# A change to a kernel

A Trainium2 kernel in raw Bass. Each change is traced through the code before it is run; then its result is given, and at the end why.

## The inputs

From the reference program:

~~~python
kernel_name = 'mk_prb_d1_jaxref_r8_1775c2'
~~~

The reference program's inputs, by name, type and shape:

~~~text
L0_attn_hidden_states: float32 [8, 256, 128]
L0_attn_Wq: float32 [128, 128]
L0_attn_Wf: float32 [128, 128]
L0_attn_Wi: float32 [128, 128]
L0_attn_g_weight: float32 [128]
L0_attn_Wo: float32 [128, 128]
L0_ffn_centroids: float32 [8, 128]
L0_ffn_Wp: float32 [128, 128]
L0_ffn_bp: float32 [128]
L0_ffn_W1: float32 [8, 128, 512]
L0_ffn_b1: float32 [8, 512]
L0_ffn_W2: float32 [8, 512, 128]
L0_ffn_b2: float32 [8, 128]
~~~

## The kernel

This version passes the check below. Parts that the changes do not touch are left out, as marked.

~~~python
from contextlib import ExitStack
import numpy as np
import concourse.bass as bass
from concourse import mybir
F32 = mybir.dt.float32
F32R = mybir.dt.float32r
BF16 = mybir.dt.bfloat16
I32 = mybir.dt.int32
U32 = mybir.dt.uint32
ALU = mybir.AluOpType
ACT = mybir.ActivationFunctionType
AX = mybir.AxisListType
P = 128
def gla_and_routed_experts(
    nc: bass.Bass,
    x_in: bass.AP,
    wq_in: bass.AP,
    wf_in: bass.AP,
    wi_in: bass.AP,
    gw_in: bass.AP,
    wo_in: bass.AP,
    cent_in: bass.AP,
# ... lines 23 to 29 left out
):
    BATCH, T, D = x_in.shape
    H = 8
    DK = D // H
    E, _, F = w1_in.shape
    N = BATCH * T
    NB = N // P
    GB = 2
    G = BATCH // GB
    GT = GB * T
    BPG = GT // P
    TOPK = 2
    PAIRS = TOPK * NB
    TILES = (N * TOPK + E * (P - 1)) // P
    FC = F // P
    BANK = 512
    TP = T + 2
    QUAD = 4
    QUADS = DK // QUAD
    STEPS = G * DK
    LN_EPS = RMS_EPS = 1e-5
    MAX_NORM, BALL_EPS, NORM_CAP = 0.95, 1e-7, 0.99
    ARG_MIN = float(np.float32(1.0) + np.float32(BALL_EPS))
    FAR = 1e30
    RSQRT_GUESS = float(0x5F3759DF)
    NEWTON = 3
    WARM = 8
    QSCALE = float(DK) ** -0.5
    ROWS_OUT = TOPK * N
    SH = P.bit_length() - 1
    assert D == P and GB == 2 and GT == BANK and F == BANK and TILES == 39 and DK * H == D and N & (N - 1) == 0
    STATES = 4
    PRODUCTS = 2 * QUAD
    SPREADS = 8
    LAG = 6
    XRS = 6
    XTS = 3
    W1S = 8
    HGS = 3
    YBS = 4
    PER_TILE = 2 * FC + 1
    UNITS_OF_STEPS, STEPS_OF_UNITS = 20, 3
    FIRST_STEP = 4
    UNITS = (TILES + 1) * PER_TILE
    SUMS_AT = (7, 9, 11, 13)
    VALUES_AT = (9, 11, 13, 15)
    DIAGONALS_FROM = 20
    DV_ROW = 576
    xn_dram = nc.dram_tensor("normalised_rows", (N, D), F32).ap()
    dv_dram = nc.dram_tensor("value_differences", (G, P, DV_ROW), F32).ap()
    ys_dram = nc.dram_tensor("expert_rows_out", (ROWS_OUT, D), F32).ap()
    with ExitStack() as ctx:
        def sb(name, shape, dt=F32):
            return ctx.enter_context(nc.sbuf_tensor(name, shape, dt))
        def sem(name):
            return ctx.enter_context(nc.semaphore(name))
        banks = ctx.enter_context(nc.psum_tensor("banks", [P, 8, BANK], F32))
        bank = [banks[:, i, :] for i in range(8)]
        differences = banks[:, 2:4, :].rearrange("p b t -> p (b t)")[:, BANK - TP:BANK + TP]
        turned_rows = [bank[i][:, 0:P] for i in range(2)]
        expert_out = [bank[2 + i][:, 0:P] for i in range(2)]
        first_out = [bank[6 + i] for i in range(2)]
        added, projected_out = bank[4], bank[5]
        norm2_ps = projected_out[:, 0:BPG]
        x_sb = sb("x_sb", [P, NB, D])
        acc = x_sb
        xn = sb("xn", [P, NB, D])
# ... lines 97 to 119 left out
        b2 = sb("b2", [P, E, D])
        warm = sb("warm", [P, 1])
        ident = sb("ident", [P, P])
        centre = sb("centre", [P, P])
        turn_q = sb("turn_q", [P, P])
        ones = sb("ones", [P, P])
        before = sb("before", [P, P])
        head_of = sb("head_of", [P, H])
        head_ones = sb("head_ones", [P, D])
        gather = sb("gather", [P, QUADS, QUAD * H])
# ... lines 130 to 136 left out
        q_t = sb("q_t", [P, G, GT])
        x_t = q_t
        gate = sb("gate", [P, BATCH, TP])
        v_t = sb("v_t", [P, G, GT])
        dv = [sb(f"dv{i}", [P, GB, TP]) for i in range(SPREADS)]
# ... lines 142 to 147 left out
        o_sq = sb("o_sq", [P, GT])
        att = sb("att", [P, G - 1, GT])
        rms = sb("rms", [P, 3, NB])
        cent = sb("cent", [E + 1, D])
        cp_bp = sb("cp_bp", [P, E + 1])
        cp_prod = sb("cp_prod", [P, 2 * E + 1])
        zz = sb("zz", [P, NB])
# ... lines 155 to 192 left out
        y_rows = sb("y_rows", [P, TOPK, NB, D])
# ... lines 194 to 196 left out
        weigh = xn[:].rearrange("p (k n) d -> p k n d", k=TOPK)
# ... lines 198 to 202 left out
        s_b2 = sem("s_b2")
        s_wo = sem("s_wo")
        s_w2 = sem("s_w2")
        s_const = sem("s_const")
# ... lines 207 to 227 left out
        s_taken = sem("s_taken")
# ... lines 229 to 244 left out
        s_scan = sem("s_scan")
        s_qs = sem("s_qs")
        s_red = sem("s_red")
        s_qv = sem("s_qv")
        s_ot = sem("s_ot")
        s_osq = sem("s_osq")
        s_norm = sem("s_norm")
        s_att = sem("s_att")
        s_att_sb = sem("s_att_sb")
        s_mean = sem("s_mean")
        s_rms = sem("s_rms")
        s_acc = sem("s_acc")
        s_xs = [sem(f"s_xs{i}") for i in range(XRS)]
        s_b2f = sem("s_b2f")
        s_w1of = [sem(f"s_w1of{i}") for i in range(W1S)]
        s_primed = sem("s_primed")
        s_tr = sem("s_tr")
        s_xst = sem("s_xst")
        s_l1 = sem("s_l1")
        s_hg = sem("s_hg")
        s_l2 = sem("s_l2")
        s_yb = sem("s_yb")
# ... lines 267 to 269 left out
        s_fin = sem("s_fin")
# ... lines 271 to 276 left out
        def in_quads(a):
            return a.rearrange("p (c q h) -> p c q h", c=QUAD, h=H)
        def by_quad(a):
            return a.rearrange("p (h q c) -> p c q h", h=H, c=QUAD)
        def tiles_of(g):
            return slice(g * BPG, (g + 1) * BPG)
        def batches_of(g):
            return slice(g * GB, (g + 1) * GB)
        PROJ = [("d", 0, 2), ("f", 0, 4), ("d", 1, 2), ("f", 1, 5), ("d", 2, 2), ("f", 2, 6), ("d", 3, 2), ("f", 3, 4)]
        PROJ += [("q", g, (5, 6, 4, 5)[g]) for g in range(G)]
        PROJ += [("i", g, (6, 4, 5, 6)[g]) for g in range(G)]
        PROJ += [("s", g, 5) for g in range(G)]
        RC = E + 1
        bp = cp_bp[:, E:E + 1]
        Z_BANK, PER_BANK, Z_BANKS = 2, 3, 6
        def z_of(n):
            return banks[:, Z_BANK + n // PER_BANK, n % PER_BANK * (D + RC):(n % PER_BANK + 1) * (D + RC)]
        def route_columns(first, last):
            return banks[:, Z_BANK:Z_BANK + Z_BANKS - 1, 0:PER_BANK * (D + RC)].rearrange("p b (n c) -> p b n c", c=D + RC)[:, :, :, first:last]
        def channels(g):
            return xn_t[:, batches_of(g), 1:T + 1]
        def following(g):
            return xn_t[:, batches_of(g), 2:T + 2]
        def taken(kind, g):
            return 1 + [k for k, (a, b, _) in enumerate(PROJ) if (a, b) == (kind, g)][0]
        def last_in_bank(k):
            earlier = [m for m in range(k) if PROJ[m][2] == PROJ[k][2]]
            return 1 + earlier[-1] if earlier else 0
        def first_of(j):
            return j % QUAD * QUADS * H + j // QUAD * H
        def units_by(n):
            return min(max(n - FIRST_STEP + 1, 0) * UNITS_OF_STEPS // STEPS_OF_UNITS, UNITS)
        def slot_after(n):
            return -(-units_by(n) // PER_TILE)
        def second_layer_step(t):
            return [n for n in range(STEPS) if units_by(n) >= (t + 1) * PER_TILE + 2 * FC][0]
        def expert_registers(engine, name, first, last):
            regs = [engine.alloc_register(f"{name}_{t}") for t in range(first, last)]
            engine.load(regs, own[0:1, first:last])
            return [engine.snap(r, min_val=0, max_val=E - 1) for r in regs]
        EACH_LOAD = 8
        RSQRT_STEPS = 2 + 3 * NEWTON
        EARLY = G - 1
        LAST_GATHER_AT, ADD_AT, OUTPUT_AT, NORMS_AT, MEAN_AT = 1, 2, 3, 6, 8
        FINISH_EACH = 2
        BY_PE, LAST = (0, 1), (3, 2)
        made = {}
        block = ctx.enter_context(nc.Block())
        @block.gpsimd
        def _(pool):
            V = nc.gpsimd
            count = [0]
            def link(ins, name=None):
                count[0] += 1
                ins.then_inc(s_const, 1)
                pool.wait_ge(s_const, count[0])
                if name:
                    made[name] = count[0]
            link(V.memset(ones[:], 1.0), "ones")
            link(V.memset(ident[:], 0.0))
            link(V.affine_select(out=ident[:], in_=ident[:], compare_op=ALU.not_equal, fill=1.0,
                                 base=0, pattern=[[-1, P]], channel_multiplier=1), "ident")
            link(V.tensor_scalar(centre[:], ident[:], 1.0 / D, None, ALU.subtract), "centre")
            link(V.memset(xn_t[:, :, 0:1], 0.0))
            link(V.memset(xn_t[:, :, T + 1:T + 3], 0.0))
            link(V.memset(gate[:, :, 0:1], 0.0))
            link(V.memset(gate[:, :, T + 1:TP], 0.0), "edges")
# ... lines 344 to 370 left out
            def fetch_rows(t):
                if t >= XRS:
                    pool.wait_ge(s_tr, t - XRS + 1)
                V.indirect_dma_start(
                    out=xs[t % XRS][:], out_offset=None, in_=xn_dram,
                    in_offset=bass.IndirectOffsetOnAxis(ap=source[:, t:t + 1], axis=0)).then_inc(s_xs[t % XRS], 16)
# ... lines 377 to 379 left out
            def return_rows(t):
                pool.wait_ge(s_yb, t + 1)
                pool.reg_add(limit, last_row, 0)
                V.indirect_dma_start(
                    out=ys_dram, out_offset=bass.IndirectOffsetOnAxis(ap=place[:, t:t + 1], axis=0),
                    in_=yb[t % YBS], in_offset=None, bounds_check=pool.snap(limit, min_val=0, max_val=ROWS_OUT - 1),
                    oob_is_err=False).then_inc(s_ys[t % YBS], 16)
            def values(g):
                pool.wait_ge(s_taken, taken("s", g))
                V.tensor_tensor(q_v[:, g, :], q_sum[:, g, :], v_t[:, g, :], ALU.mult).then_inc(s_qv, 1)
# ... lines 390 to 419 left out
            def send_rows(g):
                sp.wait_ge(s_xn, g + 1)
                sp.dma_start(xn_rows[:, tiles_of(g), :], xn[:, tiles_of(g), :]).then_inc(s_xd, 16)
            def send_differences(g):
                sp.wait_ge(s_taken, taken("d", g))
                sp.dma_start(dv_dram[g, :, 0:GB * TP], dv_rows[g]).then_inc(s_dvs[g], 16)
            def load_differences(n):
                g, j = n // DK, n % DK
                if n % DK == 0:
                    sp.wait_ge(s_dvs[g], 16)
                if n >= SPREADS:
                    sp.wait_ge(s_scan, n - SPREADS + 1)
                sp.dma_start(dv[n % SPREADS][:].rearrange("p b t -> p (b t)"),
                             bass.AP(tensor=dv_dram.tensor, offset=(g * P + first_of(j)) * DV_ROW,
                                     ap=[[DV_ROW, H], [0, DK], [1, GB * TP]])).then_inc(s_dv[n % SPREADS], 16)
# ... lines 435 to 445 left out
            def load_w1(t, e):
                sp.dma_start(w1_of[t % W1S][:], w1_in[bass.ds(e, 1), :, :].rearrange("o d f -> (o d) f")).then_inc(s_w1of[t % W1S], 16)
# ... lines 448 to 471 left out
        def _(act):
            A = nc.scalar
# ... lines 474 to 478 left out
            def channel_raw(g):
                act.wait_ge(s_xr, g + 1)
                A.copy(x_t[:, g, :], bank[g % 2][:]).then_inc(s_xt, 1)
            def squares_of_projection(n):
                act.wait_ge(s_zp, n // PER_BANK + 1)
                A.activation(qstate[:, n // BPG, n % BPG * D:(n % BPG + 1) * D], z_of(n)[:, 0:D], ACT.Square, accum_out=zz[:, n:n + 1]).then_inc(s_zq, 1)
# ... lines 485 to 502 left out
            def normalise(g):
                for n in range(g * BPG, (g + 1) * BPG):
                    last = A.activation(xn[:, n, :], x_sb[:, n, :], ACT.Identity, bias=shift[:, n:n + 1], scale=rstd[:, n:n + 1])
                last.then_inc(s_xn, 1)
            def channel_major(g):
                act.wait_ge(s_xtp, g + 1)
                A.copy(channels(g), bank[g % 2][:].rearrange("p (b t) -> p b t", b=GB)).then_inc(s_xnt, 1)
            def take(kind, g):
                k = taken(kind, g) - 1
                b = PROJ[k][2]
                act.wait_ge(s_proj, k + 1)
                rows = bank[b][:].rearrange("p (b t) -> p b t", b=GB)
                if kind == "d":
                    A.copy(dv_rows[g], differences).then_inc(s_taken, 1)
                elif kind == "i":
                    A.copy(v_t[:, g, :], bank[b][:]).then_inc(s_taken, 1)
                elif kind == "f":
                    A.activation(gate[:, batches_of(g), 1:T + 1], rows, ACT.Sigmoid).then_inc(s_taken, 1)
                elif kind == "q":
                    A.activation(q_t[:, g, :], bank[b][:], ACT.Silu).then_inc(s_taken, 1)
                else:
                    A.copy(q_sum[:, g, :], bank[b][:]).then_inc(s_taken, 1)
# ... lines 525 to 539 left out
            take("f", 2)
            take("d", 3)
            take("f", 3)
            take("q", 0)
            take("q", 1)
            act.wait_ge(s_const, made["slots"])
            act.wait_ge(s_tile, 1)
            A.activation(told[:, 0:TILES, :], in_tile[:], ACT.Copy, scale=token_no[:, 0:1]).then_inc(s_told_a, 1)
            act.wait_ge(s_b1g, 1)
            A.copy(b1[:].rearrange("p e c -> p (e c)"), bank[1][:, 0:E * FC]).then_inc(s_b1, 1)
            A.copy(gwo_q[:], bank[1][:, P:P + D]).then_inc(s_gwo, 1)
            take("q", 2)
            take("q", 3)
            for g in range(G):
                take("i", g)
            def turned(t):
                act.wait_ge(s_tr, t + 1)
                if t >= XTS:
                    act.wait_ge(s_l1, t - XTS + 1)
                A.copy(xs_t[t % XTS][:], turned_rows[t % 2]).then_inc(s_xst, 1)
            def gelu(t, e):
                act.wait_ge(s_l1, t + 1)
                if t >= HGS:
                    act.wait_ge(s_l2, t - HGS + 1)
                for c in range(FC):
                    last = A.activation(hg[t % HGS][:, c * P:(c + 1) * P], first_out[t % 2][:, c * P:(c + 1) * P], ACT.Gelu,
                                        bias=b1[:, bass.ds(e, 1), c:c + 1].rearrange("p o c -> p (o c)"))
                last.then_inc(s_hg, 1)
            def bias(t, e):
                if t >= 2:
                    act.wait_ge(s_yb, t - 1)
                A.copy(expert_out[t % 2], b2[:, bass.ds(e, 1), :].rearrange("p o d -> p (o d)")).then_inc(s_b2f, 1)
            def expert_rows(t):
                act.wait_ge(s_l2, t + 1)
                if t >= YBS:
                    act.wait_ge(s_ys[t % YBS], 16 * (t // YBS))
                A.copy(yb[t % YBS], expert_out[t % 2]).then_inc(s_yb, 1)
            def squares(g):
                act.wait_ge(s_ot, g + 1)
                if g > 0:
                    act.wait_ge(s_norm, g)
                A.activation(o_sq[:], o_t[:], ACT.Square).then_inc(s_osq, 1)
            def attended(g):
                act.wait_ge(s_att, g + 1)
                A.copy(att[:, g, :], projected_out[:]).then_inc(s_att_sb, 1)
            def weights_on_diagonals(i):
                for k in range(TOPK):
                    A.activation(weigh[:, k, i, :], ident[:], ACT.Copy, scale=weight[:, k, i:i + 1]).then_inc(s_diag, 1)
            act.wait_ge(s_own, 1)
            act.wait_ge(s_b2, 16)
            owner = []
            def expert_of(t):
                if t == len(owner):
                    owner.extend(expert_registers(act, "b_of", t, min(t + EACH_LOAD, TILES)))
                return owner[t]
            act.wait_ge(s_primed, 1)
            bias(0, expert_of(0))
            bias(1, expert_of(1))
            turned(0)
            turned(1)
            for s in range(TILES + 1):
                for g in range(G):
                    if s == slot_after(SUMS_AT[g]):
                        take("s", g)
                for g in range(EARLY):
                    if s == slot_after((g + 1) * DK + LAST_GATHER_AT):
                        squares(g)
# ... lines 607 to 614 left out
                    gelu(s, expert_of(s))
                if s > 0:
                    expert_rows(s - 1)
                    if s + 1 < TILES:
                        bias(s + 1, expert_of(s + 1))
                if s + 2 < TILES:
                    turned(s + 2)
            for g in BY_PE:
                act.wait_ge(s_ysum, g + 1)
                A.copy(acc[:, tiles_of(g), :].rearrange("p n d -> p (n d)"), bank[g][:]).then_inc(s_fin, 1)
                act.wait_ge(s_fin, g + 1)
                act.dma_start(out_rows[:, tiles_of(g), :], acc[:, tiles_of(g), :]).then_inc(s_out_a, 16)
        @block.tensor
        def _(pe):
            M = nc.tensor
            pe.wait_ge(s_const, made["ones"])
            for _ in range(WARM):
                M.matmul(bank[6][:, 0:P], ones[:], ones[:], start=True, stop=True)
            pe.wait_ge(s_const, made["ident"])
            def turn_raw(g):
                pe.wait_ge(s_x[g], 16)
                if g >= 2:
                    pe.wait_ge(s_xt, g - 1)
                for j in range(BPG):
                    last = M.transpose(bank[g % 2][:, j * P:(j + 1) * P], x_sb[:, g * BPG + j, :], ident[:])
                last.then_inc(s_xr, 1)
            def routing_product(n):
                pe.wait_ge(s_xt, n // BPG + 1)
                ins = M.matmul(z_of(n), x_t[:, n // BPG, n % BPG * P:(n % BPG + 1) * P], wz[:], start=True, stop=True)
                if n % PER_BANK == PER_BANK - 1 or n == NB - 1:
                    ins.then_inc(s_zp, 1)
# ... lines 646 to 666 left out
            def turn_group(g):
                pe.wait_ge(s_xn, g + 1)
                pe.wait_ge(s_xt, G)
                if g >= 2:
                    pe.wait_ge(s_xnt, g - 1)
                for j in range(BPG):
                    last = M.transpose(bank[g % 2][:, j * P:(j + 1) * P], xn[:, g * BPG + j, :], ident[:])
                last.then_inc(s_xtp, 1)
            weights_of = {"i": wi_q, "f": wf, "q": wq}
            def project(kind, g):
                k = taken(kind, g) - 1
                b = PROJ[k][2]
                if last_in_bank(k):
                    pe.wait_ge(s_taken, last_in_bank(k))
                if kind == "d":
                    pe.wait_ge(s_xnt, g + 1)
                    for i in range(GB):
                        rows = xn_t[:, g * GB + i, :]
                        M.matmul(differences[:, i * TP:(i + 1) * TP], wi_q[:], rows[:, 0:TP], start=True, stop=False)
                        last = M.matmul(differences[:, i * TP:(i + 1) * TP], wi_neg[:], rows[:, 1:TP + 1], start=False, stop=True)
                    last.then_inc(s_proj, 1)
                elif kind == "s":
                    pe.wait_ge(s_taken, taken("q", g))
                    M.matmul(bank[b][:], head_ones[:], q_t[:, g, :], start=True, stop=True).then_inc(s_proj, 1)
                else:
                    M.matmul(bank[b][:], weights_of[kind][:], following(g) if kind == "i" else channels(g), start=True, stop=True).then_inc(s_proj, 1)
# ... lines 693 to 715 left out
            pe.wait_ge(s_b1in, 16)
            pe.wait_ge(s_const, made["gwo"])
            pe.wait_ge(s_xnt, G)
            M.transpose(bank[1][:, 0:E * FC], b1_rows[:], ident[0:E * FC, 0:E * FC])
            M.matmul(bank[1][:, P:P + D], turn_q[:], gwo[:], start=True, stop=True).then_inc(s_b1g, 1)
            def gather_quad(k):
                q = k % QUADS
                if q == 0 and k > 0:
                    pe.wait_ge(s_ot, k // QUADS)
                for c in range(QUAD):
                    n = k * QUAD + c
                    pe.wait_ge(s_qs, n + 1)
                    last = M.matmul(added[32 * c:32 * (c + 1), :], gather[:, q, :], qstate[:, n % PRODUCTS, :],
                                    start=(q == 0), stop=(q == QUADS - 1), tile_position=(0, 32 * c))
                last.then_inc(s_red, 1)
            def output(g):
                pe.wait_ge(s_ot, g + 1)
                if g == 0:
                    pe.wait_ge(s_taken, len(PROJ))
                else:
                    pe.wait_ge(s_att_sb, g)
                    pe.wait_ge(s_mean, g)
                for j in range(BPG):
                    last = M.matmul(projected_out[:, j * D:(j + 1) * D], o_t[:, j * P:(j + 1) * P], gwo_q[:], start=True, stop=True)
                last.then_inc(s_att, 1)
            def norms(g, ps):
                pe.wait_ge(s_osq, g + 1)
                for j in range(BPG):
                    last = M.matmul(ps[:, j:j + 1], o_sq[:, j * P:(j + 1) * P], ones[:, 0:1], start=True, stop=True)
                last.then_inc(s_norm, 1)
# ... lines 746 to 753 left out
            project("q", 3)
            for g in range(G):
                project("i", g)
            def expert_turn(t):
                if t >= 2:
                    pe.wait_ge(s_xst, t - 1)
                pe.wait_ge(s_xs[t % XRS], 16 * (t // XRS + 1))
                M.transpose(turned_rows[t % 2], xs[t % XRS][:], ident[:]).then_inc(s_tr, 1)
            def first_layer(t, c):
                if c == 0:
                    pe.wait_ge(s_w1of[t % W1S], 16 * (t // W1S + 1))
                    pe.wait_ge(s_xst, t + 1)
                    if t >= 2:
                        pe.wait_ge(s_hg, t - 1)
                ins = M.matmul(first_out[t % 2][:, c * P:(c + 1) * P], w1_of[t % W1S][:, c * P:(c + 1) * P],
                               xs_t[t % XTS][:], start=True, stop=True)
                if c == FC - 1:
                    ins.then_inc(s_l1, 1)
            def second_layer(t, e, c):
                if c == 0:
                    pe.wait_ge(s_hg, t + 1)
                    pe.wait_ge(s_b2f, t + 1)
                ins = M.matmul(expert_out[t % 2], hg[t % HGS][:, c * P:(c + 1) * P],
                               w2[:, bass.ds(e, 1), c * D:(c + 1) * D].rearrange("p o f -> p (o f)"),
                               start=False, stop=(c == FC - 1), skip_group_check=True)
                if c == FC - 1:
                    ins.then_inc(s_l2, 1)
            owner = []
            def unit(u):
                s, part = u // PER_TILE, u % PER_TILE
                if part < FC:
                    if s < TILES:
                        first_layer(s, part)
                elif part < 2 * FC:
                    if s > 0:
                        if s - 1 == len(owner):
                            owner.extend(expert_registers(pe, "w2_of", s - 1, min(s - 1 + EACH_LOAD, TILES)))
                        second_layer(s - 1, owner[s - 1], part - FC)
                elif s + 2 < TILES:
                    expert_turn(s + 2)
            pe.wait_ge(s_const, made["gather"])
            pe.wait_ge(s_const, made["head_ones"])
            for n in range(STEPS):
                if n == FIRST_STEP:
                    pe.wait_ge(s_taken, taken("i", G - 1))
                    pe.wait_ge(s_own, 1)
                    pe.wait_ge(s_b1, 1)
                    pe.wait_ge(s_w2, 16)
                    for rows in expert_out:
                        last = M.matmul(rows, ident[:], ident[:], start=True, stop=True)
                    last.then_inc(s_primed, 1)
                    expert_turn(0)
                    expert_turn(1)
                begin, end = units_by(n - 1), units_by(n)
                half = (begin + end) // 2
                for u in range(begin, half):
                    unit(u)
                if n in SUMS_AT:
                    project("s", SUMS_AT.index(n))
                if n % QUAD == 1 and n > QUAD:
                    gather_quad((n - 1) // QUAD - 1)
                if n > DK and n % DK == OUTPUT_AT:
                    pe.wait_ge(s_gwo, 1)
                    output(n // DK - 1)
                if n > DK and n % DK == NORMS_AT:
                    pe.wait_ge(s_att_sb, n // DK)
                    norms(n // DK - 1, norm2_ps)
                for u in range(half, end):
                    unit(u)
            gather_quad(STEPS // QUAD - 1)
            output(G - 1)
            norms(G - 1, added[:, 0:BPG])
            pe.wait_ge(s_diag, TOPK * BPG * len(BY_PE))
            for g in BY_PE:
                pe.wait_ge(s_acc, g + 1)
                pe.wait_ge(s_yg[g], 16 * TOPK)
                for j in range(BPG):
                    n = g * BPG + j
                    M.matmul(bank[g][:, j * D:(j + 1) * D], ident[:], acc[:, n, :], start=True, stop=False)
                    for k in range(TOPK):
                        last = M.matmul(bank[g][:, j * D:(j + 1) * D], weigh[:, k, n, :], y_rows[:, k, n, :],
                                        start=False, stop=(k == TOPK - 1))
                last.then_inc(s_ysum, 1)
        @block.vector
        def _(dve):
            V = nc.vector
            chain = [0]
            def settled(ins):
                chain[0] += 1
                ins.then_inc(s_dve, 1)
                return chain[0]
            def link(ins):
                dve.wait_ge(s_dve, settled(ins))
            def rsqrt(y, x, t):
                yield V.tensor_scalar(t.bitcast(I32), x.bitcast(I32), 1, None, ALU.logical_shift_right)
                yield V.tensor_scalar(y.bitcast(I32), t.bitcast(I32), -1.0, RSQRT_GUESS, ALU.mult, ALU.add)
                for _ in range(NEWTON):
                    yield V.tensor_tensor(t, y, y, ALU.mult)
                    yield V.scalar_tensor_tensor(out=t, in0=t, scalar=-0.5, in1=x, op0=ALU.mult, op1=ALU.mult)
                    yield V.scalar_tensor_tensor(out=y, in0=t, scalar=1.5, in1=y, op0=ALU.add, op1=ALU.mult)
# ... lines 854 to 877 left out
            def spans(first, last):
                for g in range(first, last):
                    dve.wait_ge(s_x[g], 16)
                    for n in range(g * BPG, (g + 1) * BPG):
                        yield V.bn_stats(stats[:, n, :], x_sb[:, n, :])
            def aggregate(first, last):
                for n in range(first * BPG, last * BPG):
                    ins = V.bn_aggr(mean_var[:, n, :], stats[:, n, :])
                return ins
# ... lines 887 to 910 left out
            def tok(a):
                return a[:].unsqueeze(2).to_broadcast([P, NB, E])
            def exp(a):
                return a.unsqueeze(1).to_broadcast([P, NB, E])
# ... lines 915 to 1016 left out
            def lanes(h):
                ks = slice(h * NB, (h + 1) * NB)
                V.tensor_tensor(in_lane[:, :, ks], lane[:, ks].unsqueeze(1).to_broadcast([P, P, NB]), lane_no[:, :, ks], ALU.is_equal).then_inc(s_lane, 1)
# ... lines 1020 to 1027 left out
            def places():
                dve.wait_ge(s_inv, 1)
                link(V.tensor_copy(token_of[:], bank[7][:, 0:TILES]))
                link(V.scalar_tensor_tensor(out=place_f[:], in0=bank[7][:, TILES:2 * TILES], scalar=-float(P), in1=token_of[:], op0=ALU.mult, op1=ALU.subtract))
                link(V.tensor_scalar(place[:], place_f[:], float(ROWS_OUT), None, ALU.add))
                V.tensor_scalar(source[:], place[:], N - 1, None, ALU.bitwise_and).then_inc(s_place, 1)
            def scan(n):
                g = n // DK
                dve.wait_ge(s_dv[n % SPREADS], 16 * (n // SPREADS + 1))
                dve.wait_ge(s_taken, taken("f", g))
                if n < G:
                    dve.wait_ge(s_dvs[n], 16)
                if n >= STATES:
                    dve.wait_ge(s_qs, n - STATES + 1)
                V.tensor_tensor_scan(state[n % STATES][:].rearrange("p b t -> p (b t)"),
                                     gate[:, batches_of(g), :].rearrange("p b t -> p (b t)"),
                                     dv[n % SPREADS][:].rearrange("p b t -> p (b t)"), 0.0, ALU.mult, ALU.add).then_inc(s_scan, 1)
            def times_q(n):
                g = n // DK
                dve.wait_ge(s_scan, n + 1)
                dve.wait_ge(s_taken, taken("q", g))
                if n >= PRODUCTS:
                    dve.wait_ge(s_red, n // QUAD - 1)
                V.tensor_tensor(qstate[:, n % PRODUCTS, :].rearrange("p (b t) -> p b t", b=GB), state[n % STATES][:, :, 1:T + 1],
                                q_t[:, g, :].rearrange("p (b t) -> p b t", b=GB), ALU.mult).then_inc(s_qs, 1)
            def add_up(g):
                dve.wait_ge(s_red, (g + 1) * QUADS)
                dve.wait_ge(s_qv, g + 1)
                if g > 0:
                    dve.wait_ge(s_att, g)
                    dve.wait_ge(s_osq, g)
                V.tensor_tensor(o_t[:], added[:], q_v[:, g, :], ALU.add).then_inc(s_ot, 1)
            def mean(g, ps):
                dve.wait_ge(s_norm, g + 1)
                V.tensor_scalar(rms[:, 0, tiles_of(g)], ps, 1.0 / D, RMS_EPS, ALU.mult, ALU.add).then_inc(s_mean, 1)
            def add_attention(n, rows):
                return V.scalar_tensor_tensor(out=acc[:, n, :], in0=rows, scalar=rms[:, 1, n:n + 1], in1=x_sb[:, n, :], op0=ALU.mult, op1=ALU.add)
            def roots(first, last, done):
                tiles = slice(first * BPG, last * BPG)
                dve.wait_ge(s_mean, last)
                for k, ins in enumerate(rsqrt(rms[:, 1, tiles], rms[:, 0, tiles], rms[:, 2, tiles])):
                    ins.then_inc(s_rms, 1)
                    yield
                    dve.wait_ge(s_rms, done + k + 1)
            def finish_early():
                yield from roots(0, EARLY, 0)
                dve.wait_ge(s_att_sb, EARLY)
                for g in range(EARLY):
                    for j in range(BPG):
                        ins = add_attention(g * BPG + j, att[:, g, j * D:(j + 1) * D])
                        if j == BPG - 1:
                            ins.then_inc(s_acc, 1)
                        yield
            def add_rows(g, k):
                for n in range(g * BPG, (g + 1) * BPG):
                    ins = V.scalar_tensor_tensor(out=acc[:, n, :], in0=y_rows[:, k, n, :], scalar=weight[:, k, n:n + 1],
                                                 in1=acc[:, n, :], op0=ALU.mult, op1=ALU.add)
                return ins
            finishing = finish_early()
            scan(0)
            for n in range(STEPS):
# ... lines 1089 to 1092 left out
                for half in range(2):
                    if n < DK:
                        next(of_tokens, None)
                    elif n >= EARLY * DK + MEAN_AT:
                        if n == EARLY * DK + MEAN_AT and half == 0:
                            mean(EARLY - 1, norm2_ps)
                        else:
                            for _ in range(FINISH_EACH):
                                next(finishing, None)
                    elif n % DK == MEAN_AT and half == 0:
                        mean(n // DK - 1, norm2_ps)
                    if half == 0:
                        times_q(n)
                if n > DK and n % DK == ADD_AT:
# ... lines 1107 to 1112 left out
            add_up(g)
            dve.wait_ge(s_ot, G)
            V.tensor_tensor(o_sq[:], o_t[:], o_t[:], ALU.mult).then_inc(s_osq, 1)
            link(add_rows(g, 1))
            mean(g, added[:, 0:BPG])
            for _ in roots(g, G, RSQRT_STEPS):
                pass
            dve.wait_ge(s_att, G)
            for j in range(BPG):
                ins = add_attention(g * BPG + j, projected_out[:, j * D:(j + 1) * D])
            ins.then_inc(s_last, 1)
            dve.wait_ge(s_acc, EARLY)
            for g in LAST[1:]:
                dve.wait_ge(s_yg[g], 16 * TOPK)
                link(add_rows(g, 0))
                add_rows(g, 1).then_inc(s_last, 1)
_INS = ["L0_attn_hidden_states", "L0_attn_Wq", "L0_attn_Wf", "L0_attn_Wi", "L0_attn_g_weight", "L0_attn_Wo",
        "L0_ffn_centroids", "L0_ffn_Wp", "L0_ffn_bp", "L0_ffn_W1", "L0_ffn_b1", "L0_ffn_W2", "L0_ffn_b2"]
def kernel(**inputs):
# ... lines 1132 to 1137 left out
    for name in _INS:
        a = _np.ascontiguousarray(inputs[name])
        arrays[f"in_{name}_dram"] = a
        args.append(nc.dram_tensor(f"in_{name}_dram", a.shape, _mybir.dt.from_np(a.dtype), kind="ExternalInput").ap())
    shape = inputs["L0_attn_hidden_states"].shape
    args.append(nc.dram_tensor("out_0_dram", shape, _mybir.dt.float32, kind="ExternalOutput").ap())
# ... lines 1144 to 1147 left out
~~~

## The check

Each version is built for the chip and then run in the instruction-level simulator with its race detector on. The run must end, and the outputs must be finite and agree with the reference within bounds. A version can fail by a data race, a semaphore race, a deadlock, NaN or inf, wrong values, a read of memory that it has not written, or a refusal by the build. The simulator fills memory that was never written with NaN and refuses most reads of bytes that still belong to an earlier tile. The race detector takes semaphore waits and drains, with what follows from them, as order. Queue order serves between TensorE's matmuls and transposes, except in the row-tile case below; on another engine it does not order a compute instruction's write after an earlier compute instruction's read, whatever the distance. It also counts as data races, when nothing orders them, two engines on one PSUM bank and 32-partition quadrant, reads included; two matmuls from different row tiles of one tiling mode into one bank and quadrant; and two Pool instructions in which different Q7 cores both read or both write the same 16 partitions, the cores being counted from each operand's start partition. A wait on an engine's compute instruction covers its earlier compute instructions. Most reads of SBUF or PSUM bytes last written under another tensor's name are refused, padding included.

## Change 1, to the kernel above

~~~diff
--- before.py
+++ after.py
@@ -71,7 +71,6 @@
     UNITS_OF_STEPS, STEPS_OF_UNITS = 20, 3
     FIRST_STEP = 4
     UNITS = (TILES + 1) * PER_TILE
-    SUMS_AT = (7, 9, 11, 13)
     VALUES_AT = (9, 11, 13, 15)
     DIAGONALS_FROM = 20
     DV_ROW = 576
@@ -86,11 +85,12 @@
         banks = ctx.enter_context(nc.psum_tensor("banks", [P, 8, BANK], F32))
         bank = [banks[:, i, :] for i in range(8)]
         differences = banks[:, 2:4, :].rearrange("p b t -> p (b t)")[:, BANK - TP:BANK + TP]
-        turned_rows = [bank[i][:, 0:P] for i in range(2)]
-        expert_out = [bank[2 + i][:, 0:P] for i in range(2)]
+        gate_now, q_now = differences, bank[5]
+        expert_out = [bank[i][:, 0:P] for i in range(2)]
+        turned_rows = [bank[i][:, P:2 * P] for i in range(2)]
+        norm2_ps = [bank[i][:, 2 * P:2 * P + BPG] for i in range(2)]
         first_out = [bank[6 + i] for i in range(2)]
-        added, projected_out = bank[4], bank[5]
-        norm2_ps = projected_out[:, 0:BPG]
+        added = projected_out = bank[4]
         x_sb = sb("x_sb", [P, NB, D])
         acc = x_sb
         xn = sb("xn", [P, NB, D])
@@ -123,6 +123,7 @@
         centre = sb("centre", [P, P])
         turn_q = sb("turn_q", [P, P])
         ones = sb("ones", [P, P])
+        first_row = sb("first_row", [P, P])
         before = sb("before", [P, P])
         head_of = sb("head_of", [P, H])
         head_ones = sb("head_ones", [P, D])
@@ -148,6 +149,7 @@
         o_sq = sb("o_sq", [P, GT])
         att = sb("att", [P, G - 1, GT])
         rms = sb("rms", [P, 3, NB])
+        norm2 = sb("norm2", [P, (G - 1) * BPG])
         cent = sb("cent", [E + 1, D])
         cp_bp = sb("cp_bp", [P, E + 1])
         cp_prod = sb("cp_prod", [P, 2 * E + 1])
@@ -255,9 +257,9 @@
         s_rms = sem("s_rms")
         s_acc = sem("s_acc")
         s_xs = [sem(f"s_xs{i}") for i in range(XRS)]
-        s_b2f = sem("s_b2f")
         s_w1of = [sem(f"s_w1of{i}") for i in range(W1S)]
-        s_primed = sem("s_primed")
+        s_gate = sem("s_gate")
+        s_qin = sem("s_qin")
         s_tr = sem("s_tr")
         s_xst = sem("s_xst")
         s_l1 = sem("s_l1")
@@ -283,9 +285,7 @@
         def batches_of(g):
             return slice(g * GB, (g + 1) * GB)
         PROJ = [("d", 0, 2), ("f", 0, 4), ("d", 1, 2), ("f", 1, 5), ("d", 2, 2), ("f", 2, 6), ("d", 3, 2), ("f", 3, 4)]
-        PROJ += [("q", g, (5, 6, 4, 5)[g]) for g in range(G)]
-        PROJ += [("i", g, (6, 4, 5, 6)[g]) for g in range(G)]
-        PROJ += [("s", g, 5) for g in range(G)]
+        PROJ += [(kind, g, (0, 6, 4)[(G * k + g) % 3]) for k, kind in enumerate("qis") for g in range(G)]
         RC = E + 1
         bp = cp_bp[:, E:E + 1]
         Z_BANK, PER_BANK, Z_BANKS = 2, 3, 6
@@ -310,6 +310,8 @@
             return -(-units_by(n) // PER_TILE)
         def second_layer_step(t):
             return [n for n in range(STEPS) if units_by(n) >= (t + 1) * PER_TILE + 2 * FC][0]
+        def norms_before(g):
+            return [t for t in range(TILES) if (t + 1) * PER_TILE + FC >= units_by((g + 1) * DK + NORMS_AT - 1)][0]
         def expert_registers(engine, name, first, last):
             regs = [engine.alloc_register(f"{name}_{t}") for t in range(first, last)]
             engine.load(regs, own[0:1, first:last])
@@ -317,7 +319,7 @@
         EACH_LOAD = 8
         RSQRT_STEPS = 2 + 3 * NEWTON
         EARLY = G - 1
-        LAST_GATHER_AT, ADD_AT, OUTPUT_AT, NORMS_AT, MEAN_AT = 1, 2, 3, 6, 8
+        LAST_GATHER_AT, ADD_AT, OUTPUT_AT, NORMS_AT, ROOTS_AT = 1, 2, 3, 6, 9
         FINISH_EACH = 2
         BY_PE, LAST = (0, 1), (3, 2)
         made = {}
@@ -337,6 +339,8 @@
             link(V.affine_select(out=ident[:], in_=ident[:], compare_op=ALU.not_equal, fill=1.0,
                                  base=0, pattern=[[-1, P]], channel_multiplier=1), "ident")
             link(V.tensor_scalar(centre[:], ident[:], 1.0 / D, None, ALU.subtract), "centre")
+            link(V.memset(first_row[:], 0.0))
+            link(V.memset(first_row[0:1, :], 1.0))
             link(V.memset(xn_t[:, :, 0:1], 0.0))
             link(V.memset(xn_t[:, :, T + 1:T + 3], 0.0))
             link(V.memset(gate[:, :, 0:1], 0.0))
@@ -540,7 +544,11 @@
             take("f", 2)
             take("d", 3)
             take("f", 3)
+            act.wait_ge(s_taken, taken("f", G - 1))
+            A.copy(gate_now, gate[:, batches_of(0), :].rearrange("p b t -> p (b t)")).then_inc(s_gate, 1)
             take("q", 0)
+            act.wait_ge(s_taken, taken("q", 0))
+            A.copy(q_now[:], q_t[:, 0, :]).then_inc(s_qin, 1)
             take("q", 1)
             act.wait_ge(s_const, made["slots"])
             act.wait_ge(s_tile, 1)
@@ -552,6 +560,8 @@
             take("q", 3)
             for g in range(G):
                 take("i", g)
+            for g in range(G):
+                take("s", g)
             def turned(t):
                 act.wait_ge(s_tr, t + 1)
                 if t >= XTS:
@@ -565,12 +575,11 @@
                     last = A.activation(hg[t % HGS][:, c * P:(c + 1) * P], first_out[t % 2][:, c * P:(c + 1) * P], ACT.Gelu,
                                         bias=b1[:, bass.ds(e, 1), c:c + 1].rearrange("p o c -> p (o c)"))
                 last.then_inc(s_hg, 1)
-            def bias(t, e):
-                if t >= 2:
-                    act.wait_ge(s_yb, t - 1)
-                A.copy(expert_out[t % 2], b2[:, bass.ds(e, 1), :].rearrange("p o d -> p (o d)")).then_inc(s_b2f, 1)
             def expert_rows(t):
                 act.wait_ge(s_l2, t + 1)
+                for g in range(EARLY):
+                    if t == norms_before(g):
+                        A.copy(norm2[:, tiles_of(g)], norm2_ps[t % 2]).then_inc(s_mean, 1)
                 if t >= YBS:
                     act.wait_ge(s_ys[t % YBS], 16 * (t // YBS))
                 A.copy(yb[t % YBS], expert_out[t % 2]).then_inc(s_yb, 1)
@@ -586,21 +595,14 @@
                 for k in range(TOPK):
                     A.activation(weigh[:, k, i, :], ident[:], ACT.Copy, scale=weight[:, k, i:i + 1]).then_inc(s_diag, 1)
             act.wait_ge(s_own, 1)
-            act.wait_ge(s_b2, 16)
             owner = []
             def expert_of(t):
                 if t == len(owner):
                     owner.extend(expert_registers(act, "b_of", t, min(t + EACH_LOAD, TILES)))
                 return owner[t]
-            act.wait_ge(s_primed, 1)
-            bias(0, expert_of(0))
-            bias(1, expert_of(1))
             turned(0)
             turned(1)
             for s in range(TILES + 1):
-                for g in range(G):
-                    if s == slot_after(SUMS_AT[g]):
-                        take("s", g)
                 for g in range(EARLY):
                     if s == slot_after((g + 1) * DK + LAST_GATHER_AT):
                         squares(g)
@@ -615,13 +617,11 @@
                     gelu(s, expert_of(s))
                 if s > 0:
                     expert_rows(s - 1)
-                    if s + 1 < TILES:
-                        bias(s + 1, expert_of(s + 1))
                 if s + 2 < TILES:
                     turned(s + 2)
             for g in BY_PE:
                 act.wait_ge(s_ysum, g + 1)
-                A.copy(acc[:, tiles_of(g), :].rearrange("p n d -> p (n d)"), bank[g][:]).then_inc(s_fin, 1)
+                A.copy(acc[:, tiles_of(g), :].rearrange("p n d -> p (n d)"), bank[6 + g][:]).then_inc(s_fin, 1)
                 act.wait_ge(s_fin, g + 1)
                 act.dma_start(out_rows[:, tiles_of(g), :], acc[:, tiles_of(g), :]).then_inc(s_out_a, 16)
         @block.tensor
@@ -721,7 +721,7 @@
             def gather_quad(k):
                 q = k % QUADS
                 if q == 0 and k > 0:
-                    pe.wait_ge(s_ot, k // QUADS)
+                    pe.wait_ge(s_att_sb, k // QUADS)
                 for c in range(QUAD):
                     n = k * QUAD + c
                     pe.wait_ge(s_qs, n + 1)
@@ -730,11 +730,6 @@
                 last.then_inc(s_red, 1)
             def output(g):
                 pe.wait_ge(s_ot, g + 1)
-                if g == 0:
-                    pe.wait_ge(s_taken, len(PROJ))
-                else:
-                    pe.wait_ge(s_att_sb, g)
-                    pe.wait_ge(s_mean, g)
                 for j in range(BPG):
                     last = M.matmul(projected_out[:, j * D:(j + 1) * D], o_t[:, j * P:(j + 1) * P], gwo_q[:], start=True, stop=True)
                 last.then_inc(s_att, 1)
@@ -754,9 +749,14 @@
             project("q", 3)
             for g in range(G):
                 project("i", g)
+            pe.wait_ge(s_const, made["head_ones"])
+            for g in range(G):
+                project("s", g)
             def expert_turn(t):
                 if t >= 2:
                     pe.wait_ge(s_xst, t - 1)
+                if t >= 4:
+                    pe.wait_ge(s_yb, t - 3)
                 pe.wait_ge(s_xs[t % XRS], 16 * (t // XRS + 1))
                 M.transpose(turned_rows[t % 2], xs[t % XRS][:], ident[:]).then_inc(s_tr, 1)
             def first_layer(t, c):
@@ -772,10 +772,16 @@
             def second_layer(t, e, c):
                 if c == 0:
                     pe.wait_ge(s_hg, t + 1)
-                    pe.wait_ge(s_b2f, t + 1)
+                    pe.wait_ge(s_xst, min(t + 3, TILES))
+                    if t >= 2:
+                        pe.wait_ge(s_yb, t - 1)
+                    for g in range(EARLY):
+                        if t == norms_before(g):
+                            norms(g, norm2_ps[t % 2])
+                    M.matmul(expert_out[t % 2], first_row[:], b2[:, bass.ds(e, 1), :].rearrange("p o d -> p (o d)"), start=True, stop=False)
                 ins = M.matmul(expert_out[t % 2], hg[t % HGS][:, c * P:(c + 1) * P],
                                w2[:, bass.ds(e, 1), c * D:(c + 1) * D].rearrange("p o f -> p (o f)"),
-                               start=False, stop=(c == FC - 1), skip_group_check=True)
+                               start=False, stop=(c == FC - 1))
                 if c == FC - 1:
                     ins.then_inc(s_l2, 1)
             owner = []
@@ -792,46 +798,39 @@
                 elif s + 2 < TILES:
                     expert_turn(s + 2)
             pe.wait_ge(s_const, made["gather"])
-            pe.wait_ge(s_const, made["head_ones"])
             for n in range(STEPS):
                 if n == FIRST_STEP:
-                    pe.wait_ge(s_taken, taken("i", G - 1))
+                    pe.wait_ge(s_taken, len(PROJ))
+                    pe.wait_ge(s_b2, 16)
                     pe.wait_ge(s_own, 1)
                     pe.wait_ge(s_b1, 1)
                     pe.wait_ge(s_w2, 16)
-                    for rows in expert_out:
-                        last = M.matmul(rows, ident[:], ident[:], start=True, stop=True)
-                    last.then_inc(s_primed, 1)
                     expert_turn(0)
                     expert_turn(1)
                 begin, end = units_by(n - 1), units_by(n)
                 half = (begin + end) // 2
                 for u in range(begin, half):
                     unit(u)
-                if n in SUMS_AT:
-                    project("s", SUMS_AT.index(n))
                 if n % QUAD == 1 and n > QUAD:
                     gather_quad((n - 1) // QUAD - 1)
                 if n > DK and n % DK == OUTPUT_AT:
                     pe.wait_ge(s_gwo, 1)
                     output(n // DK - 1)
-                if n > DK and n % DK == NORMS_AT:
-                    pe.wait_ge(s_att_sb, n // DK)
-                    norms(n // DK - 1, norm2_ps)
                 for u in range(half, end):
                     unit(u)
             gather_quad(STEPS // QUAD - 1)
             output(G - 1)
-            norms(G - 1, added[:, 0:BPG])
+            pe.wait_ge(s_yb, TILES)
+            norms(G - 1, norm2_ps[0])
             pe.wait_ge(s_diag, TOPK * BPG * len(BY_PE))
             for g in BY_PE:
                 pe.wait_ge(s_acc, g + 1)
                 pe.wait_ge(s_yg[g], 16 * TOPK)
                 for j in range(BPG):
                     n = g * BPG + j
-                    M.matmul(bank[g][:, j * D:(j + 1) * D], ident[:], acc[:, n, :], start=True, stop=False)
+                    M.matmul(bank[6 + g][:, j * D:(j + 1) * D], ident[:], acc[:, n, :], start=True, stop=False)
                     for k in range(TOPK):
-                        last = M.matmul(bank[g][:, j * D:(j + 1) * D], weigh[:, k, n, :], y_rows[:, k, n, :],
+                        last = M.matmul(bank[6 + g][:, j * D:(j + 1) * D], weigh[:, k, n, :], y_rows[:, k, n, :],
                                         start=False, stop=(k == TOPK - 1))
                 last.then_inc(s_ysum, 1)
         @block.vector
@@ -1034,22 +1033,29 @@
             def scan(n):
                 g = n // DK
                 dve.wait_ge(s_dv[n % SPREADS], 16 * (n // SPREADS + 1))
-                dve.wait_ge(s_taken, taken("f", g))
+                if n % DK == 0 and g > 0:
+                    dve.wait_ge(s_taken, taken("f", g))
+                    dve.wait_ge(s_scan, n)
+                    V.tensor_copy(gate_now, gate[:, batches_of(g), :].rearrange("p b t -> p (b t)")).then_inc(s_gate, 1)
+                dve.wait_ge(s_gate, g + 1)
                 if n < G:
                     dve.wait_ge(s_dvs[n], 16)
                 if n >= STATES:
                     dve.wait_ge(s_qs, n - STATES + 1)
                 V.tensor_tensor_scan(state[n % STATES][:].rearrange("p b t -> p (b t)"),
-                                     gate[:, batches_of(g), :].rearrange("p b t -> p (b t)"),
-                                     dv[n % SPREADS][:].rearrange("p b t -> p (b t)"), 0.0, ALU.mult, ALU.add).then_inc(s_scan, 1)
+                                     gate_now, dv[n % SPREADS][:].rearrange("p b t -> p (b t)"), 0.0, ALU.mult, ALU.add).then_inc(s_scan, 1)
             def times_q(n):
                 g = n // DK
+                if n % DK == 0 and g > 0:
+                    dve.wait_ge(s_taken, taken("q", g))
+                    dve.wait_ge(s_qs, n)
+                    V.tensor_copy(q_now[:], q_t[:, g, :]).then_inc(s_qin, 1)
                 dve.wait_ge(s_scan, n + 1)
-                dve.wait_ge(s_taken, taken("q", g))
+                dve.wait_ge(s_qin, g + 1)
                 if n >= PRODUCTS:
                     dve.wait_ge(s_red, n // QUAD - 1)
                 V.tensor_tensor(qstate[:, n % PRODUCTS, :].rearrange("p (b t) -> p b t", b=GB), state[n % STATES][:, :, 1:T + 1],
-                                q_t[:, g, :].rearrange("p (b t) -> p b t", b=GB), ALU.mult).then_inc(s_qs, 1)
+                                q_now.rearrange("p (b t) -> p b t", b=GB), ALU.mult).then_inc(s_qs, 1)
             def add_up(g):
                 dve.wait_ge(s_red, (g + 1) * QUADS)
                 dve.wait_ge(s_qv, g + 1)
@@ -1057,20 +1063,23 @@
                     dve.wait_ge(s_att, g)
                     dve.wait_ge(s_osq, g)
                 V.tensor_tensor(o_t[:], added[:], q_v[:, g, :], ALU.add).then_inc(s_ot, 1)
-            def mean(g, ps):
-                dve.wait_ge(s_norm, g + 1)
-                V.tensor_scalar(rms[:, 0, tiles_of(g)], ps, 1.0 / D, RMS_EPS, ALU.mult, ALU.add).then_inc(s_mean, 1)
+            def mean(first, last, sums):
+                tiles = slice(first * BPG, last * BPG)
+                V.tensor_scalar(rms[:, 0, tiles], sums, 1.0 / D, RMS_EPS, ALU.mult, ALU.add).then_inc(s_rms, 1)
             def add_attention(n, rows):
                 return V.scalar_tensor_tensor(out=acc[:, n, :], in0=rows, scalar=rms[:, 1, n:n + 1], in1=x_sb[:, n, :], op0=ALU.mult, op1=ALU.add)
             def roots(first, last, done):
                 tiles = slice(first * BPG, last * BPG)
-                dve.wait_ge(s_mean, last)
+                dve.wait_ge(s_rms, done)
                 for k, ins in enumerate(rsqrt(rms[:, 1, tiles], rms[:, 0, tiles], rms[:, 2, tiles])):
                     ins.then_inc(s_rms, 1)
                     yield
                     dve.wait_ge(s_rms, done + k + 1)
             def finish_early():
-                yield from roots(0, EARLY, 0)
+                dve.wait_ge(s_mean, EARLY)
+                mean(0, EARLY, norm2[:])
+                yield
+                yield from roots(0, EARLY, 1)
                 dve.wait_ge(s_att_sb, EARLY)
                 for g in range(EARLY):
                     for j in range(BPG):
@@ -1093,14 +1102,9 @@
                 for half in range(2):
                     if n < DK:
                         next(of_tokens, None)
-                    elif n >= EARLY * DK + MEAN_AT:
-                        if n == EARLY * DK + MEAN_AT and half == 0:
-                            mean(EARLY - 1, norm2_ps)
-                        else:
-                            for _ in range(FINISH_EACH):
-                                next(finishing, None)
-                    elif n % DK == MEAN_AT and half == 0:
-                        mean(n // DK - 1, norm2_ps)
+                    elif n >= EARLY * DK + ROOTS_AT:
+                        for _ in range(FINISH_EACH):
+                            next(finishing, None)
                     if half == 0:
                         times_q(n)
                 if n > DK and n % DK == ADD_AT:
@@ -1114,8 +1118,9 @@
             dve.wait_ge(s_ot, G)
             V.tensor_tensor(o_sq[:], o_t[:], o_t[:], ALU.mult).then_inc(s_osq, 1)
             link(add_rows(g, 1))
-            mean(g, added[:, 0:BPG])
-            for _ in roots(g, G, RSQRT_STEPS):
+            dve.wait_ge(s_norm, G)
+            mean(g, G, norm2_ps[0])
+            for _ in roots(g, G, RSQRT_STEPS + 2):
                 pass
             dve.wait_ge(s_att, G)
             for j in range(BPG):
~~~

### Trace

1. Hunks in order.
- `SUMS_AT` goes.
- PSUM map: `gate_now` = `differences` (banks 2 and 3), `q_now` = bank 5. `expert_out`, `turned_rows` and `norm2_ps` share banks 0/1 at columns 0:128, 128:256, 256:260. `added` and `projected_out` are both bank 4.
- New SBUF `first_row` and `norm2`; semaphores `s_gate` and `s_qin` replace `s_b2f` and `s_primed`.
- PROJ banks for q, i, s become 0,6,4 in rotation. New `norms_before`; ROOTS_AT replaces MEAN_AT.
- Pool builds `first_row`.
- ACT copies `gate_now` and `q_now`, takes "s" early, loses `bias`, copies `norm2`, and reads `bank[6 + g]` at the end.
- PE: new waits in `gather_quad`, `expert_turn`, `second_layer`; waits leave `output`; the bias becomes a matmul; norms move; final sums go to banks 6/7.
- DVE: scan and times_q read PSUM and refill it per group; mean and roots are renumbered on `s_rms`.

2. Constants: D=128, DK=16, T=256, TP=258, N=2048, E=8 (4096+1016=5112, //128=39), G=4, BPG=4, QUADS=4, STEPS=64, PER_TILE=9, UNITS=360. PROJ has 8+12=20 entries. Banks: q 0,6,4,0; i 6,4,0,6; s 4,0,6,4.

3. Does q0 overwrite bank 0 unread? `last_in_bank` gives 0, so project waits for nothing. The last printed earlier user is `turn_group(2)`, read by `channel_major(2)`. `project("d", 3)` precedes q0 in PROJ and waits `s_xnt` 4. Closed. The other q, i, s entries wait on the previous take of their bank, e.g. i2 on q3. Routing products in left-out lines may use banks; that is not guessed at.

4. `gate_now`: ACT waits `s_taken` 8, which covers its read of d3 (7), then writes columns 254:512 of bank 2 and 0:258 of bank 3. No printed PE line writes 2/3 afterwards. Gate edges come from Pool; PE reads xn_t edges, written before "edges", for d, and ACT follows through `s_proj`. The PE wait for "edges" is not printed. `q_now` waits `s_taken` 9, past f1, bank 5's last PE user. The DVE operands are legal: fp32 writes, and one PSUM input in the scan and in the multiply.

5. Refill at n=16: `dve.wait_ge(s_scan, n)` with 16 scans done, copy, then `s_gate` >= 2. The DVE increment is issued only after `s_gate` >= 1 was met, so no other increment can satisfy that wait. times_q waits `s_qs` 16 and then `s_qin` 2; the same holds at n=32 and n=48. The dropped wait on take("q",0) also protected qstate (the projection squares); `s_qin` 1 is a later ACT increment and covers it.

6. Banks 0/1. PE order for one parity: expert_turn(t+2) at unit 9t+8, second_layer(t) at 9(t+1)+4, expert_turn(t+4) at 9(t+2)+8.
- second_layer(t) waits `s_xst` t+3, so turned(t+2) has been read, and `s_yb` t-1, so expert_rows(t-2) has been read.
- expert_turn(t+4) waits `s_yb` t+1, so expert_rows(t) has been read.
- t=0: `s_xst` 3 needs turned(2) in ACT slot 0 and expert_turn(2) at unit 8, before unit 13. t=37 and t=38: capped at 39, when no later turn exists.
- Before expert_turn(0): `s_taken` 20 covers all takes and the bank 1 copies for b1 and gwo, which ACT issued earlier.
No conflict remains here.

7. Does another start=True hit the bank during an open accumulation? The Trainium skill's PSUM page says first_mm clears bits over the whole bank. Between the bias matmul and c=3 only gather_quad or output (bank 4) can fall; norms run just before the bias, and expert_turn is part 8, after. Norm data in columns 256:260 survives, as only bits are cleared. The chain is intact.

8. Bias value: `first_row` has ones in row 0, so out[m,d] = b2[0,e,d]. b2 was copied across all 128 partitions before, so every row is filled and finite. PE waits `s_b2` 16, and "gather" follows first_row's links. PE owns its register e. Closed.

9. Bank 4: gather group 0 starts at n=5, after `s_taken` 20. add_up reads after `s_red` 4; output(0) waits `s_ot` 1; attended(0) waits `s_att` 1; gather_quad(4) at n=21 waits `s_att_sb` 1. The removed `s_taken` and `s_att_sb` waits in output are replaced by these; the `s_mean` wait guarded `norm2_ps`, which has left output's bank.

10. Could n=21 deadlock? By then units below 116 are issued (113 plus half of 7). attended sits in left-out lines; at slot_after(19) = ceil(106/9) = 12 it needs ACT through slot 11, whose last unit is 107. For g=1, slot 24 needs unit 215 against 223; for g=2, slot 36 needs 323 against 329. That margin holds, given that placement.

11. `norms_before`: limits 120, 226, 333 give t = 12, 24, 36, units 121, 229, 337. squares(g) runs in ACT slots 11, 23, 34, ahead of each. squares(1) and squares(2) wait `s_norm` 1 and 2, already met at tiles 12 and 24. ACT copies norm2 after `s_l2` t+1, before the `s_yb` increment, so the next PE write is held. norm2 is [P,12], filled by three copies.

12. finish_early: nexts run n=57..63, 7*2*2=28; needed 1+11+12=24. `s_mean` 3 needs unit 340, run at n=55, with no need of DVE steps beyond 57. `s_rms`: mean 1, roots end at 12, final mean 13, and `RSQRT_STEPS + 2` = 13. Matched.

13. o_sq written by DVE at the end: norms(2) read it earlier. `s_mean` 3 follows `s_l2` 37, which follows those matmuls, so the order survives the loss of the `s_norm` wait.

14. Tail: `s_yb` 39 frees bank 0 for norms(3); DVE waits `s_norm` 4. PE then writes banks 6/7, whose gelu reads ended with `s_hg` 39, waited in second_layer(38). DVE reads banks 0 and 4, disjoint. `s_osq` 4 is reached without waiting for PE's tail, so there is no cycle.

15. take("s") now writes q_sum earlier. Its allocation is left out; no printed line shows another owner. ACT expert_of is called 0,1,2,... by gelu, so loads at 0, 8, 16 still fit. SBUF growth is 512+48 bytes per partition.

16. Forecast: no printed line breaks. The riskiest access is the bias and second-layer write into a bank that ACT also reads for turned rows; `pe.wait_ge(s_xst, min(t + 3, TILES))` with the `s_yb` wait closes it. Remaining doubt is in left-out lines: q_sum's storage, routing banks, attended's slot. A pass is expected.

Verdict before the run: it passes the check (chance of passing: 80 in 100).

### Result

The version passed the check. It also gave the right result on a Trainium2 chip.

## Why change 1 passed

A near version failed with a data race:

~~~text
RaceCondition: Single-core race (core 0)
WRITE(banks) without proper synchronization with prior op READ(banks) which is DVE instruction #185, but this WRITE is only synchronized with DVE instructions through #183.
Prior Instruction I-5405 : DVE TensorScalarPtr wait:S[s_qs]>=12 out=[dt.float32@state3_set:[[516, 128], [1, 516]]] in=[dt.float32@banks_set+1278:[[4096, 128], [1, 516]], 0, dt.float32@dv7_set:[[516, 128], [1, 516]]] op0=AluOpType.mult reverse0=False op1=AluOpType.add reverse1=False apply_transpose=False is_tensor_scalar_addr=False is_scalar_tensor_tensor=True is_tensor_tensor_scan=True negate_second_output=False  update:S[s_scan]++1
[cut]
~~~

From that version to this one:

~~~diff
--- before.py
+++ after.py
@@ -1036,4 +1036,5 @@
                 if n % DK == 0 and g > 0:
                     dve.wait_ge(s_taken, taken("f", g))
+                    dve.wait_ge(s_scan, n)
                     V.tensor_copy(gate_now, gate[:, batches_of(g), :].rearrange("p b t -> p (b t)")).then_inc(s_gate, 1)
                 dve.wait_ge(s_gate, g + 1)
@@ -1048,4 +1049,5 @@
                 if n % DK == 0 and g > 0:
                     dve.wait_ge(s_taken, taken("q", g))
+                    dve.wait_ge(s_qs, n)
                     V.tensor_copy(q_now[:], q_t[:, g, :]).then_inc(s_qin, 1)
                 dve.wait_ge(s_scan, n + 1)
~~~

The place most easily broken is the refill of a PSUM operand that Vector work has just read. At n=16 `V.tensor_copy(gate_now, ...)` overwrites columns that scan(15) reads. The near version lacked `dve.wait_ge(s_scan, n)` there. Its message fits: the prior read is a scan whose `wait:S[s_qs]>=12` is 15 - 4 + 1, so n=15, and `banks_set+1278` is 2*512 + 254, the start of `gate_now`. The message prints no writer; the refill at n=16 is the likely one, its order reaching Vector instruction #183 and not #185. With the wait, 16 finished scans precede the write.

The deciding rule is the check's, shown in the message: outside TensorE, queue order does not put a compute instruction's write after an earlier compute instruction's read. The Trainium skill warns that Vector's drain is no data fence, measured for read-after-write; for a write after a read it gives no measurement.

The second added line, `dve.wait_ge(s_qs, n)`, does the same for `q_now`: at n=16 it covers the read by times_q(15), while scan(16) and scan(17) ask `s_qs` only for 13 and 14. A run with that line alone missing is not shown. Earlier, `gate` and `q_t` were read directly from SBUF, with no refill to order.

The trace in hindsight. Step 5 decided it: it takes the refill at n=16 with `s_scan` and `s_qs` at 16, though it speaks of semaphore order and does not say that the waits guard an overwrite of bytes still being read.

Step 14 is false in "`s_osq` 4 is reached without waiting for PE's tail": the last `add_up` waits `s_red` 16, from `gather_quad(STEPS // QUAD - 1)`, issued after PE's loop. No cycle follows, as that gather precedes norms(3).

Steps 3, 4, 8, 10 and 15 lean on left-out lines: routing banks, the edges wait, b2's fill and gather's place, attended's slot, `q_sum`'s storage. The pass settles these for the simulator; the correct chip result is a separate observation.

To carry over. When an operand read in place becomes a PSUM copy refilled per group on the engine that reads it, check that each refill waits for the completion count of the last reader, since under this check queue order outside TensorE does not order a compute instruction's write after an earlier compute instruction's read.
